# A change to a kernel

A Trainium2 kernel in raw Bass. Each change is traced through the code before it is run; then its result is given, and at the end why.

## The inputs

From the reference program:

~~~python
kernel_name = 'mk_adj_preln_d4_adj_r2_19f644'
~~~

The reference program's inputs, by name, type and shape:

~~~text
x: float32 [8, 1024, 128]
adj: int32 [8, 1024, 1024]
L0_gnn_W: float32 [256, 128]
L0_gnn_b: float32 [128]
L1_gnn_W: float32 [128, 128]
L1_gnn_a: float32 [256, 1]
L2_gnn_W: float32 [128, 128]
L2_gnn_a: float32 [32]
L2_gnn_bias: float32 [128]
L3_gnn_a_0: float32 [128, 1]
L3_gnn_a_1: float32 [128, 1]
L3_gnn_a_2: float32 [128, 1]
L3_gnn_a_3: float32 [128, 1]
~~~

## The kernel

This version passes the check below. Parts that the changes do not touch are left out, as marked.

~~~python
from contextlib import ExitStack
import concourse.bass as bass
from concourse import mybir
ALU = mybir.AluOpType
ACT = mybir.ActivationFunctionType
AX = mybir.AxisListType
F32 = mybir.dt.float32
BF16 = mybir.dt.bfloat16
I32 = mybir.dt.int32
U16 = mybir.dt.uint16
P = 128
EPS = 1e-5
FIRST = 25
HEADS = 8
KINDS = 4
NEG = -float(2 ** 66)
LOWEST = -3.0e38
SLOPE1, SLOPE2, SLOPE3 = 0.4, 0.2, 0.2
PAD = 16
def graph_layers(nc, x, adj, W0, b0, W1, a1, W2, a2, bias2, a3, out):
    B, N, D = x.shape
    T = N // P
    HALF = N // 2
# ... lines 24 to 30 stand in the diff
    GROUPS = ROWS // QUAD
    GROUPS2 = HEADS * T // QUAD
    SLOTS = 2 * HEADS
    A_H0, A_H1, A_PARTS1, A_MASK1, A_H2, A_PARTS2 = 0, 1, 2, 3, 3 + T // 2, 4 + T // 2
    A_S2, A_MASK2 = A_PARTS2 + 1, A_PARTS2 + 2
    A_BACK = A_MASK2 + HEADS * T // 2
    A_H3, A_L3 = A_BACK + 1, A_BACK + 2
# ... lines 38 to 40 left out
    B_MASK2 = B_U2 + HEADS // 2
    B_BACK = B_MASK2 + HEADS * T // 2
# ... lines 43 to 46 left out
    C_L2 = C_U2 + HEADS // 2
# ... lines 48 to 51 left out
    hrows = nc.dram_tensor("hrows", [B * STRIDE, D], F32, kind="Internal").ap()
    x_view = x.rearrange("b (t p) f -> b p t f", p=P)
# ... lines 54 to 58 left out
    with ExitStack() as ctx:
        def sb(name, shape, dt):
            return ctx.enter_context(nc.sbuf_tensor(name, shape, dt))
        def psum(name, shape, dt):
            return ctx.enter_context(nc.psum_tensor(name, shape, dt))
        def sem(name):
            return ctx.enter_context(nc.semaphore(name))
        identity = sb("identity", [P, P], F32)
        identity16 = sb("identity16", [P, P], BF16)
        ones = sb("ones", [P, P], F32)
        ones16 = sb("ones16", [P, 1], BF16)
        zeros = sb("zeros", [PAD, D], F32)
        countdown = sb("countdown", [P, N], U16)
        row_base = sb("row_base", [P, B], F32)
        w0_own = sb("w0_own", [D, D], F32)
        w0_agg = sb("w0_agg", [D, D], F32)
        b0_row = sb("b0_row", [1, D], F32)
        w1 = sb("w1", [D, D], F32)
        w2 = sb("w2", [D, D], F32)
        bias2_cols = sb("bias2_cols", [P, 2], F32)
        a3_cols = sb("a3_cols", [D, KINDS], F32)
        w1_a = sb("w1_a", [D, 2], F32)
        w2_a = sb("w2_a", [D, 2 * HEADS], F32)
        pick = sb("pick", [96, HEADS, P], BF16)
        xg = sb("xg", [P, T, D], F32)
        h = sb("h", [P, T, D], F32)
        hT = sb("hT", [D, N], F32)
        s = sb("s", [P, T, D], F32)
        adj_nat = sb("adj_nat", [P, 2, T, N], BF16)
        adj_turned = sb("adj_turned", [P, T, N], BF16)
        agg = sb("agg", [P, T, D], F32)
        U = sb("U", [P, HEADS, N], F32)
        W = sb("W", [P, SLOTS, N], F32)
        V = sb("V", [P, T, HEADS], F32)
# ... lines 93 to 98 left out
        adj_in = sb("adj_in", [P, 2, N], I32)
        key = sb("key", [P, N], F32)
        top = sb("top", [P, 8 * ROUNDS], F32)
        index = sb("index", [P, 2, FIRST], I32)
        near = sb("near", [P, FIRST, D], F32)
        near_max = sb("near_max", [P, D], F32)
        mask_rows = sb("mask_rows", [P, 2, N], BF16)
        mask_row = mask_rows[:, 0, :]
        su = sb("su", [P, T, HEADS], F32)
        rest = sb("rest", [P, T, HEADS], F32)
        parts = sb("parts", [P, T, 96], BF16)
        part_rows = sb("part_rows", [96, N], BF16)
        peak = sb("peak", [P, 8], F32)
        minus_max = sb("minus_max", [P, 8], F32)
        total = sb("total", [P, 8], F32)
        inv_total = sb("inv_total", [P, 8], F32)
        a1_all = agg[:, 0:2, :].rearrange("p a f -> p (a f)")
        a2_all = agg[:, 2, 0:2 * HID]
        s_now = sb("s_now", [P, D], F32)
        peak3 = sb("peak3", [P, 2], F32)
        minus_max3 = sb("minus_max3", [P, 2], F32)
        total3 = sb("total3", [P, 2], F32)
# ... lines 121 to 126 stand in the diff
        aggT = W[:, 7, :]
        gelu_out = W[:, 0, :]
        sums_turned = [W[:, 8 + q, :] for q in range(2)]
        probsT = [W[:, 4 + q, :].rearrange("p (t i) -> p t i", t=T) for q in range(2)]
        psA = psum("psA", [P, N], F32)
        psB = psum("psB", [P, N], F32)
# ... lines 133 to 140 stand in the diff
        out_stored = sem("out_stored")
        gathered = [sem(f"gathered{c}") for c in range(2)]
        zeroed = sem("zeroed")
        consts_made = sem("consts_made")
        cleared = sem("cleared")
        weights_made = sem("weights_made")
        first_var = sem("first_var")
        first_std = sem("first_std")
        first_scale = sem("first_scale")
        first_h = sem("first_h")
        var_ready = sem("var_ready")
        std_ready = sem("std_ready")
        scale_ready = sem("scale_ready")
        h_ready = sem("h_ready")
        hT_ready = sem("hT_ready")
        adj_nat_ready = sem("adj_nat_ready")
        adj_turned_ready = sem("adj_turned_ready")
# ... lines 158 to 163 stand in the diff
        B_full, B_free = sem("B_full"), sem("B_free")
        C_full, C_free = sem("C_full"), sem("C_free")
        O_full, O_free = sem("O_full"), sem("O_free")
        parts_ready = sem("parts_ready")
        part_rows_ready = sem("part_rows_ready")
        u_ready = sem("u_ready")
        masks_ready = sem("masks_ready")
# ... lines 171 to 188 left out
        passed = sem("passed")
        block = ctx.enter_context(nc.Block())
        @block.sync
        def _(sp):
            a1_row = a1.rearrange("n c -> (c n)")
            loads = [
                (w0_own[:], W0[0:D, :]), (w0_agg[:], W0[D:2 * D, :]),
                (b0_row[:], b0.rearrange("(c n) -> c n", c=1)),
                (w1[:], W1), (a1_all, a1_row.partition_broadcast(P)),
                (w2[:], W2), (a2_all, a2.partition_broadcast(P)),
            ]
# ... lines 200 to 227 stand in the diff
                sp.dma_start(h[:], hrows[bass.ds(b * STRIDE, N), :].rearrange("(t p) f -> p t f", p=P))\
                    .then_inc(h_loaded, 16)
            def graph(b, prep):
                if prep:
                    load_adj_tile(b + 1, 0)
                    load_adj_tile(b + 1, 1)
                sp.wait_ge(out_stored, b * 16 + 1)
                sp.sem_inc(passed, 1)
                load_x(b)
                if prep:
                    for t in range(2, T):
                        load_adj_tile(b + 1, t)
                    sp.wait_ge(O_full, b * O_USES + O_USES)
                    sp.sem_inc(passed, 1)
                    load_h(b + 1)
            load_h(0)
            sp.sem_inc(out_stored, 1)
            with sp.Fori(0, B - 1) as b:
                graph(b, True)
            graph(B - 1, False)
            sp.wait_ge(out_stored, B * 16 + 1)
        @block.gpsimd
        def _(pool):
            nc.gpsimd.memset(identity[:], 0.0).then_inc(zeroed, 1)
            nc.gpsimd.memset(identity16[:], 0.0).then_inc(zeroed, 1)
            nc.gpsimd.memset(zeros[:], 0.0).then_inc(zeroed, 1)
            nc.gpsimd.memset(ones[:], 1.0).then_inc(consts_made, 1)
            nc.gpsimd.memset(ones16[:], 1.0).then_inc(consts_made, 1)
            pool.wait_ge(zeroed, 3)
            for m in (identity, identity16):
                nc.gpsimd.affine_select(out=m[:], in_=m[:], compare_op=ALU.not_equal, fill=1.0, base=0,
                                        pattern=[[-1, P]], channel_multiplier=1).then_inc(consts_made, 1)
            nc.gpsimd.memset(bias2_cols[:], 0.0).then_inc(cleared, 1)
            nc.gpsimd.memset(parts[:], 0.0).then_inc(cleared, 1)
            nc.gpsimd.memset(pick[:], 0.0).then_inc(zeroed, 1)
            pool.wait_ge(zeroed, 4)
            for part in range(3):
                pool.wait_ge(consts_made, 4 + part)
                rows = pick[32 * part:32 * part + HEADS, :, :]
                nc.gpsimd.affine_select(out=rows, in_=rows, compare_op=ALU.not_equal, fill=1.0, base=0,
                                        pattern=[[-1, HEADS], [0, P]], channel_multiplier=1).then_inc(consts_made, 1)
            pool.wait_ge(consts_made, 7)
            nc.gpsimd.iota(countdown[:], pattern=[[-1, N]], base=N, channel_multiplier=0,
# ... lines 271 to 291 stand in the diff
            eng.wait_ge(adj_in_loaded[0], (b * (T // 2) + (i + (T - 1)) // 2) * 16)
            eng.wait_ge(adj_in_loaded[1], (b * (T // 2) + (i + (T - 2)) // 2) * 16)
        @block.vector
        def _(dve):
            def norm_stats(xv, ready, made, count, scaled):
                for t in range(T):
                    nc.vector.bn_stats(stats[:, t, :], xv[:, t, :])
                dve.drain()
                for t in range(T):
                    nc.vector.bn_aggr(mean_var[:, t, :], stats[:, t, :])
                dve.drain()
                nc.vector.tensor_scalar(var_eps[:], mean_var[:, :, 1], EPS, None, ALU.add).then_inc(ready, 1)
                dve.wait_ge(made, count)
                nc.vector.reciprocal(rstd[:], std[:])
# ... lines 306 to 333 stand in the diff
                nc.vector.scalar_tensor_tensor(out=key[:], in0=row, scalar=0.0, in1=countdown[:],
                                               op0=ALU.not_equal, op1=ALU.mult).then_inc(adj_keyed, 1)
            def list_round(r):
                dve.drain()
                nc.vector.max(out=top[:, 8 * r:8 * r + 8], in_=key[:])
                if r < ROUNDS - 1:
                    dve.drain()
                    nc.vector.match_replace(out=key[:], in_to_replace=top[:, 8 * r:8 * r + 8],
                                            in_values=key[:], imm_value=0.0)
            def list_index(b, dst):
                dve.drain()
                nc.vector.tensor_scalar(dst.rearrange("p a n -> p (a n)"), top[:, 0:FIRST], -1.0, row_base[:, bass.ds(b, 1)],
                                        ALU.mult, ALU.add).then_inc(index_ready, 1)
            def neighbour_list(b, t, q):
                wait_tile(dve, b, t, q)
                list_keys(adj_in[:, q:q + 1, :])
                for r in range(ROUNDS):
                    list_round(r)
                list_index(b, index[:, q:q + 1, :])
            def max_part(b, t, c):
                row = agg[:, bass.ds(t, 1), :].rearrange("p a f -> p (a f)")
                part = PARTS[c]
                size = len(part) * 16
                dve.drain()
                dve.wait_ge(gathered[c], b * (T * size) + t * size + size)
                nc.vector.reduce_max(row if c == 0 else near_max[:],
                                     near[:, part.start:part.stop, :].rearrange("p k f -> p f k"),
                                     AX.X).then_inc(near_used[c], 1)
                if c == 1:
                    dve.drain()
                    nc.vector.tensor_tensor(row, row, near_max[:], ALU.max).then_inc(agg_ready, 1)
# ... lines 365 to 374 stand in the diff
                dve.wait_ge(O_full, b * O_USES + o_use + 1)
                uv = acc[:, 0:2 * T * heads].rearrange("p (t c h) -> p t c h", t=T, c=2)
                u, v = uv[:, :, 0, :], uv[:, :, 1, :]
                nc.vector.tensor_scalar(V[:, :, 0:heads], v, 1.0 - slope, None, ALU.mult).then_inc(v_ready, 1)
                nc.vector.tensor_scalar(su[:, :, 0:heads], u, slope, None, ALU.mult)
                if layer == 2:
                    nc.vector.tensor_copy(many_kinds[:], acc[0:1, HALF:HALF + 1]).then_inc(many_kinds_ready, 1)
                dve.drain()
                dve.sem_inc(O_free, 1)
                src = su
                for part in range(3):
                    dst = parts[:, :, 32 * part:32 * part + heads]
                    last = nc.vector.tensor_copy(dst, src[:, :, 0:heads])
                    if part < 2:
                        dve.drain()
                        nc.vector.tensor_tensor(rest[:, :, 0:heads], src[:, :, 0:heads], dst, ALU.subtract)
                        dve.drain()
                        src = rest
                last.then_inc(parts_ready, 1)
            def score_row(b, n, slot, a_first, b_first):
# ... lines 395 to 398 left out
                dve.sem_inc(passed, 1)
                col = slot % 8
                nc.vector.tensor_tensor_reduce(out=W[:, slot, :], in0=W[:, slot, :], in1=ps[:], scale=1.0,
                                               scalar=LOWEST, op0=ALU.add, op1=ALU.max,
                                               accum_out=peak[:, col:col + 1]).then_inc(free, 1)
            def shifts(lo):
                nc.vector.tensor_scalar(minus_max[:, lo:lo + 4], peak[:, lo:lo + 4], -1.0, None,
# ... lines 406 to 412 stand in the diff
                dve.wait_ge(x_loaded, b * 16 + 16)
                dve.wait_ge(O_full, b * O_USES + O_L0 + 1)
                nc.vector.scalar_tensor_tensor(out=flat(xg[:]), in0=acc[:], scalar=0.0, in1=flat(xg[:]),
                                               op0=ALU.max, op1=ALU.add).then_inc(x_updated, 1)
                dve.wait_ge(x_updated, b * 4 + 1)
                dve.sem_inc(O_free, 1)
                normalise(b, 1)
                if prep:
                    wait_tile(dve, b + 1, 1, 1)
                    list_keys(adj_in[:, 1:2, :])
                    for r in range(ROUNDS - 1):
                        list_round(r)
                dve.drain()
                dve.wait_ge(C_full, b * C_USES + C_VALUES + 1)
                nc.vector.tensor_tensor(near_max[:], psC[:, 0:P], identity[:], ALU.mult)
                dve.drain()
                nc.vector.reduce_sum(squares[:], near_max[:], AX.X)
                dve.drain()
                nc.vector.tensor_tensor(beyond[:], squares[:], psC[:, P:P + 1], ALU.not_equal).then_inc(beyond_ready, 1)
                dve.drain()
                dve.sem_inc(C_free, 1)
                if prep:
                    list_round(ROUNDS - 1)
                    list_index(b + 1, index[:, 1:2, :])
                split_left(b, 1, SLOPE1, 1, O_V1)
                if prep:
                    max_part(b + 1, 0, 0)
                for g in range(2):
                    for jt in range(4 * g, 4 * g + 4):
# ... lines 442 to 446 left out
                        nc.vector.tensor_scalar(mask_rows[:, jt % 2, :], adj_turned[:, jt, :], 0.0, NEG,
                                                ALU.is_le, ALU.mult).then_inc(masks_ready, 1)
                        if jt >= 4 * g + 1:
                            score_row(b, jt, jt - 1, A_MASK1 + (jt - 1) // 2 + 1, B_MASK1 + (jt - 1) // 2 + 1)
                    if prep and g == 0:
                        max_part(b + 1, 0, 1)
                    jt = 4 * g + 3
                    score_row(b, jt + 1, jt, A_MASK1 + jt // 2 + 1, B_MASK1 + jt // 2 + 1)
                    dve.drain()
                    shifts(4 * g)
                def scale_s1(g):
                    dve.wait_ge(row_probs, b * ROWS + 4 * g + 4)
                    nc.vector.reciprocal(inv_total[:, 4 * g:4 * g + 4], total[:, 4 * g:4 * g + 4])
                    dve.drain()
                    for jt in range(4 * g, 4 * g + 4):
                        last = nc.vector.tensor_scalar(s[:, jt, :], s[:, jt, :], inv_total[:, jt:jt + 1], None,
                                                       ALU.mult)
# ... lines 464 to 466 left out
                for jt in range(T):
                    nc.vector.tensor_scalar(adj_turned[:, jt, :], adj_turned[:, jt, :], 0.0, NEG,
                                            ALU.is_equal, ALU.mult).then_inc(masks_ready, 1)
                scale_s1(1)
                if prep:
                    neighbour_list(b + 1, 2, 0)
                    neighbour_max(b + 1, 1)
# ... lines 474 to 477 left out
                if prep:
                    neighbour_list(b + 1, 3, 1)
                split_left(b, 2, SLOPE2, HEADS, O_V2)
                if prep:
                    neighbour_max(b + 1, 2)
                    neighbour_list(b + 1, 4, 0)
                dve.wait_ge(s_ready, b * 2 + 2)
                def scale_s(jt, lo):
                    dve.wait_ge(row_probs, b * ROWS + jt * HEADS + (T + lo + QUAD))
                    nc.vector.reciprocal(inv_total[:, lo:lo + 4], total[:, lo:lo + 4])
                    dve.drain()
                    dve.wait_ge(row_used, b * ROWS + jt * HEADS + (T + 8 + lo - QUAD))
                    cols = slice(lo * HID, (lo + 4) * HID)
                    nc.vector.tensor_tensor(
                        s_now[:, cols].rearrange("p (h e) -> p h e", h=4),
                        s[:, bass.ds(jt, 1), cols].rearrange("p a (h e) -> p (a h) e", h=4),
                        inv_total[:, lo:lo + 4].unsqueeze(2).to_broadcast([P, 4, HID]), ALU.mult).then_inc(s_scaled, 1)
                def next_list(i, step):
                    if not prep:
                        return
                    if step < 2:
                        max_part(b + 1, i + (T - 5), step)
                    elif step == 2:
                        wait_late_tile(dve, b + 1, i)
                        list_keys(adj_in[:, bass.ds((i + 1) % 2, 1), :])
                    elif step < 3 + ROUNDS:
                        list_round(step - 3)
                        if step == 2 + ROUNDS:
                            list_index(b + 1, index[:, bass.ds((i + 1) % 2, 1), :])
                def score_group(i, k, in_between):
                    jt, lo = i * 2 + k // 2, k % 2 * QUAD
                    for hd in range(lo, lo + QUAD):
                        score_row(b, jt * HEADS + (T + hd + 1), k % 4 * QUAD + hd % QUAD,
# ... lines 511 to 514 left out
                    dve.drain()
# ... lines 516 to 519 left out
                dve.sem_inc(passed, 1)
# ... lines 521 to 529 left out
                for q, (ps, full, count, free) in enumerate(((psA, A_full, b * A_USES + A_BACK + 1, A_free),
# ... lines 531 to 537 left out
                    dve.drain()
                    dve.sem_inc(free, 1)
                dve.sem_inc(x_updated, 1)
# ... lines 541 to 550 left out
                def select(it, q):
                    nat = adj_nat[:, bass.ds(b % 2, 1), bass.ds(it, 1), :].rearrange("p c a n -> p (c a n)")
                    dve.wait_ge(C_full, b * C_USES + it + (C_L3 - 1))
                    nc.vector.tensor_scalar(mask_row, nat, 1.0, NEG, ALU.not_equal, ALU.mult)
                    for k in range(1, KINDS):
                        nc.vector.tensor_scalar(kind_mask[:, k, :], nat, k + 1.0, None, ALU.is_equal)
                    dve.drain()
                    for k in range(KINDS):
# ... lines 559 to 561 left out
                        if k == 0:
                            nc.vector.tensor_tensor(W[:, q, :], ps[:], mask_row, ALU.add).then_inc(free, 1)
                        else:
                            dve.sem_inc(passed, 1)
                            nc.vector.copy_predicated(W[:, q, :], kind_mask[:, k, :], ps[:]).then_inc(free, 1)
                        dve.drain()
                    nc.vector.scalar_tensor_tensor(out=W[:, q, :], in0=W[:, q, :], scalar=SLOPE3, in1=W[:, q, :],
                                                   op0=ALU.mult, op1=ALU.max)
                    dve.drain()
                    nc.vector.reduce_max(peak3[:, q:q + 1], W[:, q, :], AX.X)
                    dve.drain()
                    nc.vector.tensor_scalar(minus_max3[:, q:q + 1], peak3[:, q:q + 1], -1.0, None,
                                            ALU.mult).then_inc(selected, 1)
                def finish_rows(it, q):
                    dve.wait_ge(probs3, b * T + it + 1)
                    nc.vector.reciprocal(inv_total3[:, q:q + 1], total3[:, q:q + 1])
                    dve.drain()
                    dve.wait_ge(O_full, b * O_USES + it + (O_L3 + 1))
                    xt = xg[:, bass.ds(it, 1), :].rearrange("p a f -> p (a f)")
                    nc.vector.scalar_tensor_tensor(out=xt, in0=acc[:, q * HALF:q * HALF + D], scalar=inv_total3[:, q:q + 1],
                                                   in1=xt, op0=ALU.mult, op1=ALU.add).then_inc(O_free, 1)
                def prepare_single(it, half, q):
                    nat = adj_nat[:, bass.ds(b % 2, 1), bass.ds(it, 1), :].rearrange("p c a n -> p (c a n)")
                    full, count = ((A_full, b * A_USES + half + A_L3), (B_full, b * B_USES + half + B_L3))[q]
                    dve.wait_ge(full, count)
                    nc.vector.tensor_scalar(mask_rows[:, q, :], nat, 1.0, NEG, ALU.not_equal, ALU.mult)
                    nc.vector.tensor_scalar(scaledT[:, q, 0, :], hT[:, bass.ds(it * P, P)], a3_cols[:, 0:1], None,
                                            ALU.mult)
                    dve.drain()
                    dve.sem_inc(left_scaled, 1)
                def single_row(it, half, q):
# ... lines 593 to 596 left out
                    dve.sem_inc(passed, 1)
                    nc.vector.tensor_tensor_reduce(out=W[:, q, :], in0=W[:, q, :], in1=ps[:], scale=1.0,
                                                   scalar=LOWEST, op0=ALU.add, op1=ALU.max,
                                                   accum_out=peak3[:, q:q + 1]).then_inc(free, 1)
                    dve.drain()
                    nc.vector.tensor_scalar(minus_max3[:, q:q + 1], peak3[:, q:q + 1], -SLOPE3, None,
                                            ALU.mult).then_inc(selected, 1)
                dve.wait_ge(many_kinds_ready, b + 1)
                dve.sem_inc(passed, 1)
                kinds = dve.value_load(many_kinds[0:1, 0:1], min_val=0, max_val=P)
                with dve.If(kinds == 0):
# ... lines 608 to 610 left out
                    with dve.Fori(0, T // 2 - 1) as pair:
                        it = pair * 2
                        prepare_single(it + 2, pair + 1, 0)
                        single_row(it + 1, pair, 1)
                        finish_rows(it, 0)
                        prepare_single(it + 3, pair + 1, 1)
                        single_row(it + 2, pair + 1, 0)
                        finish_rows(it + 1, 1)
                    single_row(T - 1, T // 2 - 1, 1)
                    if prep:
                        neighbour_max(b + 1, T - 1)
                    finish_rows(T - 2, 0)
                    finish_rows(T - 1, 1)
                    dve.drain()
                    for count in (A_full, A_free, B_full, B_free):
                        dve.sem_inc(count, 2 * T - T // 2)
                with dve.Else():
# ... lines 628 to 630 left out
                    with dve.Fori(0, T // 2 - 1) as pair:
                        it = pair * 2
# ... lines 633 to 639 left out
                    if prep:
                        neighbour_max(b + 1, T - 1)
                    finish_rows(T - 2, 0)
                    finish_rows(T - 1, 1)
                    dve.drain()
                nc.vector.memset(peak[:, 0:1], 0.0).then_inc(x_updated, 1)
            with dve.Fori(0, B - 1) as b:
                graph(b, True)
# ... lines 648 to 654 stand in the diff
                for t in range(T):
                    last = nc.scalar.activation(U[:, b, t * D:(t + 1) * D], W[:, b, t * D:(t + 1) * D], ACT.Relu,
                                                bias=minus_mean[:, t:t + 1], scale=rstd[:, t:t + 1])
                last.then_inc(first_h, 1)
            def take_adj(b, t, q):
                wait_tile(act, b, t, q)
                copy_adj(b, t, adj_in[:, q, :])
            def copy_adj(b, t, tile):
# ... lines 663 to 669 stand in the diff
                    nc.scalar.copy(dst, src).then_inc(ready, 1)
                    act.wait_ge(ready, ready_count)
                    act.sem_inc(free, 1)
                def turn_adj(jt):
                    ps, full, free, uses = ((psB, B_full, B_free, B_USES), (psC, C_full, C_free, C_USES))[jt % 2]
                    turn(full, b * uses + adj_use(jt) + 1, ps[:], adj_turned[:, jt, :], free,
                         adj_turned_ready, b * T + jt + 1)
# ... lines 677 to 694 left out
                def relus(n, slots, slope, u, v_col):
                    for slot in slots:
                        nc.scalar.activation(W[:, slot, :], u(slot), ACT.Relu, bias=v_col(slot),
                                             scale=(1.0 - slope) / slope).then_inc(row_relu, 1)
                def probabilities(group, slots):
                    act.wait_ge(shift_ready, b * GROUPS + group)
                    for slot in slots:
                        col = slot % 8
                        nc.scalar.activation(W[:, slot, :], W[:, slot, :], ACT.Exp, bias=minus_max[:, col:col + 1],
                                             accum_out=total[:, col:col + 1]).then_inc(row_probs, 1)
# ... lines 705 to 715 left out
                turn(B_full, b * B_USES + B_U1 + 1, psB[:], U[:, 0, :], B_free, u_ready, b * (1 + HEADS) + 1)
                act.wait_ge(v_ready, b * 2 + 1)
                relus(0, range(0, T), SLOPE1, lambda q: U[:, 0, :], lambda q: V[:, q, 0:1])
# ... lines 719 to 724 left out
                nc.scalar.activation(gelu_out, acc[:], ACT.Gelu).then_inc(gelu_ready, 1)
                act.wait_ge(gelu_ready, b + 1)
                act.sem_inc(O_free, 1)
# ... lines 728 to 731 left out
                for hd in range(HEADS):
                    ps, full, free, count = ((psB, B_full, B_free, b * B_USES + B_U2 + (hd // 2 + 1)),
                                             (psC, C_full, C_free, b * C_USES + C_U2 + (hd // 2 + 1)))[hd % 2]
                    turn(full, count, ps[:], U[:, hd, :], free, u_ready, b * (1 + HEADS) + (hd + 2))
                turn(A_full, b * A_USES + A_S2 + 1, psA[:], flat(s[:]), A_free, s_ready, b * 2 + 2)
                act.wait_ge(v_ready, b * 2 + 2)
                act.sem_inc(passed, 1)
# ... lines 739 to 742 left out
                def group_relus(i, k):
                    jt, lo = i * 2 + k // 2, k % 2 * QUAD
                    act.wait_ge(row_used, b * ROWS + jt * HEADS + (lo + QUAD))
                    relus(0, group_slots(k), SLOPE2, lambda slot: U[:, slot % HEADS, :],
                          lambda slot: V[:, bass.ds(jt, 1), slot % HEADS:slot % HEADS + 1].rearrange("p a e -> p (a e)"))
                group_relus(0, 0)
                act.sem_inc(passed, 1)
                with act.Fori(0, GROUPS2 // 4 - 1) as i:
# ... lines 751 to 753 left out
                    if prep:
                        wait_late_tile(act, b + 1, i)
                        act.sem_inc(passed, 1)
                        copy_adj(b + 1, i + (T - 3), adj_in[:, bass.ds((i + 1) % 2, 1), :].rearrange("p a n -> p (a n)"))
# ... lines 758 to 762 left out
                for q, (ps, full, count, free) in enumerate(((acc, O_full, b * O_USES + O_L2 + 1, O_free),
# ... lines 764 to 768 left out
                    act.sem_inc(free, 1)
                normalise(3, A_H3)
                def probabilities3(it, q, scale):
                    act.wait_ge(selected, b * T + it + 1)
                    nc.scalar.activation(W[:, q, :], W[:, q, :], ACT.Exp, bias=minus_max3[:, q:q + 1], scale=scale,
# ... lines 774 to 778 left out
                def single_relu(it, half, q):
# ... lines 780 to 783 left out
                    nc.scalar.activation(W[:, q, :], ps[:], ACT.Relu, scale=(1.0 - SLOPE3) / SLOPE3).then_inc(relu3, 1)
                act.wait_ge(many_kinds_ready, b + 1)
                act.sem_inc(passed, 1)
                kinds = act.value_load(many_kinds[0:1, 0:1], min_val=0, max_val=P)
                with act.If(kinds == 0):
# ... lines 789 to 791 left out
                    with act.Fori(0, T // 2 - 1) as pair:
                        it = pair * 2
                        turn_probabilities(it, 0)
                        probabilities3(it + 1, 1, SLOPE3)
                        single_relu(it + 2, pair + 1, 0)
                        turn_probabilities(it + 1, 1)
                        probabilities3(it + 2, 0, SLOPE3)
                        single_relu(it + 3, pair + 1, 1)
# ... lines 800 to 802 left out
                with act.Else():
                    act.sem_inc(relu3, T)
                    with act.Fori(0, T // 2) as pair:
                        for q in range(2):
                            probabilities3(pair * 2 + q, q, 1.0)
                            turn_probabilities(pair * 2 + q, q)
                act.wait_ge(x_updated, b * 4 + 4)
                act.sem_inc(passed, 1)
                act.dma_start(out_view[b], xg[:]).then_inc(out_stored, 16)
            with act.Fori(0, B - 1) as b:
                graph(b, True)
            graph(B - 1, False)
        @block.tensor
        def _(pe):
            for free in (A_free, B_free, C_free, O_free):
# ... lines 818 to 827 stand in the diff
                last.then_inc(full, 1)
            def start_sums(acc, row):
                for t in range(T):
                    mm(acc[:, t * D:(t + 1) * D], ones[0:1, :], row, t * D % HALF == 0, False)
            def graph(b):
                def turn_adj(jt):
                    ps, full, free, uses = ((psB, B_full, B_free, B_USES), (psC, C_full, C_free, C_USES))[jt % 2]
                    pe.wait_ge(free, b * uses + adj_use(jt) + 1)
                    for it in range(T):
                        tile = adj_nat[:, bass.ds(b % 2, 1), it, jt * P:(jt + 1) * P].rearrange("p c n -> p (c n)")
                        last = mm(ps[:, it * P:(it + 1) * P], tile, identity16[:])
# ... lines 839 to 845 left out
                pe.wait_ge(agg_ready, b * T + T)
# ... lines 847 to 850 left out
                start_sums(acc, b0_row[:])
                for t in range(T):
                    mm(acc[:, t * D:(t + 1) * D], hT[:, t * P:(t + 1) * P], w0_own[:], False, False)
                pe.wait_ge(aggT_ready, b + 1)
                for t in range(T):
                    last = mm(acc[:, t * D:(t + 1) * D], aggT[:, t * P:(t + 1) * P], w0_agg[:], False, False)
# ... lines 857 to 867 left out
                def spread(ps, rep, full):
                    for c in range(2):
                        last = mm(ps[:, c * HALF:(c + 1) * HALF], rep, hT[:, c * HALF:(c + 1) * HALF])
                    last.then_inc(full, 1)
                def split_rows(a_use, layer):
                    pe.wait_ge(parts_ready, b * 2 + layer)
                    pe.wait_ge(A_free, b * A_USES + a_use + 1)
                    dst = psA[0:96, 0:HALF].bitcast(BF16)
                    for t in range(T):
                        last = nc.tensor.transpose(dst[:, t * P:(t + 1) * P], parts[:, t, :], identity16[:])
                    last.then_inc(A_full, 1)
                    pe.wait_ge(part_rows_ready, b * 2 + layer)
                def spread_parts(ps, hd, full):
                    for c in range(2):
                        last = mm(ps[:, c * HALF:(c + 1) * HALF], pick[:, hd, :], part_rows[:, c * HALF:(c + 1) * HALF])
                    last.then_inc(full, 1)
                def masked_left(ps, hd, mask, full):
                    for c in range(2):
                        cols = slice(c * HALF, (c + 1) * HALF)
                        mm(ps[:, cols], pick[:, hd, :], part_rows[:, cols], True, False)
                    for c in range(2):
                        cols = slice(c * HALF, (c + 1) * HALF)
                        last = mm(ps[:, cols], identity16[:], mask(cols), False, True)
                    last.then_inc(full, 1)
                def project(ps, weight, full):
                    n = weight.shape[1]
                    for t in range(T):
                        last = mm(ps[:, t * n:(t + 1) * n], hT[:, t * P:(t + 1) * P], weight)
                    last.then_inc(full, 1)
                pe.wait_ge(C_free, b * C_USES + C_VALUES + 1)
                mm(psC[:, 0:P], ones[0:1, :], zeros[0:1, :], True, False)
                pe.sem_inc(passed, 1)
                with pe.Fori(0, T) as jt:
                    for it in range(T):
                        tile = adj_nat[:, bass.ds(b % 2, 1), it, bass.ds(jt * P, P)].rearrange("p c n -> p (c n)")
                        mm(psC[:, 0:P], tile, tile, False, False)
                        last = mm(psC[:, P:P + 1], tile, ones16[:], False, False)
                    last.then_inc(values_summed, 1)
                pe.wait_ge(values_summed, b * T + T)
                pe.sem_inc(C_full, 1)
                turn_h(1, A_H1)
                pe.wait_ge(O_free, b * O_USES + O_V1 + 1)
                project(acc, w1_a[:], O_full)
# ... lines 911 to 915 left out
                def masks1(jt):
# ... lines 917 to 920 left out
                    masked_left(ps, 0, lambda cols: mask_rows[:, jt % 2, cols], full)
# ... lines 922 to 939 left out
                pe.sem_inc(O_full, 1)
# ... lines 941 to 958 left out
                pe.sem_inc(passed, 1)
                def masks(i, k, pair):
                    jt, lo = i * 2 + k // 2, k % 2 * QUAD + pair
                    for hd in range(lo, lo + 2):
                        ps, full, free, uses, first = ((psA, A_full, A_free, A_USES, A_MASK2),
                                                       (psB, B_full, B_free, B_USES, B_MASK2))[hd % 2]
                        pe.wait_ge(free, b * uses + jt * (HEADS // 2) + (first + hd // 2 + 1))
                        masked_left(ps, hd, lambda cols: adj_turned[:, bass.ds(jt, 1), cols]
                                    .rearrange("p a n -> p (a n)"), full)
                def sums(i, k, pair):
                    if pair == 0:
                        pe.wait_ge(s_scaled, b * GROUPS + i * 4 + (k + 3))
                    dst = (acc, psC)[k % 2]
                    for q in range(pair, pair + 2):
                        hd = k % 2 * QUAD + q
# ... lines 974 to 985 left out
                pe.sem_inc(passed, 1)
# ... lines 987 to 996 left out
                pe.sem_inc(O_full, 1)
                pe.sem_inc(C_full, 1)
# ... lines 999 to 1022 left out
                def single_scores(it, half, q):
# ... lines 1024 to 1027 left out
                    for c in range(2):
                        cols = slice(c * HALF, (c + 1) * HALF)
                        mm(ps[:, cols], scaledT[:, q, 0, :], hT[:, cols], True, False)
                    for c in range(2):
                        cols = slice(c * HALF, (c + 1) * HALF)
# ... lines 1033 to 1035 left out
                pe.sem_inc(passed, 1)
# ... lines 1037 to 1075 left out
~~~

## The check

Each version is built for the chip and then run in the instruction-level simulator with its race detector on. The run must end, and the outputs must be finite and agree with the reference within bounds. A version can fail by a data race, a semaphore race, a deadlock, NaN or inf, wrong values, a read of memory that it has not written, or a refusal by the build. The simulator fills memory that was never written with NaN and refuses most reads of bytes that still belong to an earlier tile. The race detector takes semaphore waits and drains, with what follows from them, as order. Queue order serves between TensorE's matmuls and transposes, except in the row-tile case below; on another engine it does not order a compute instruction's write after an earlier compute instruction's read, whatever the distance. It also counts as data races, when nothing orders them, two engines on one PSUM bank and 32-partition quadrant, reads included; two matmuls from different row tiles of one tiling mode into one bank and quadrant; and two Pool instructions in which different Q7 cores both read or both write the same 16 partitions, the cores being counted from each operand's start partition. A wait on an engine's compute instruction covers its earlier compute instructions. Most reads of SBUF or PSUM bytes last written under another tensor's name are refused, padding included.

## Change 1, to the kernel above

~~~diff
--- before.py
+++ after.py
@@ -24,7 +24,7 @@
     HID = D // HEADS
     STRIDE = N + PAD
     ROUNDS = -(-FIRST // 8)
-    PARTS = (range(0, (FIRST + 1) // 2), range((FIRST + 1) // 2, FIRST))
+    PARTS = (range(0, 16), range(16, FIRST))
     LOADS = 7 + HEADS + KINDS
     QUAD = 4
     ROWS = T + HEADS * T
@@ -121,6 +121,7 @@
         inv_total3 = sb("inv_total3", [P, 2], F32)
         squares = sb("squares", [P, 1], F32)
         beyond = sb("beyond", [P, 1], F32)
+        long_lists = sb("long_lists", [1, T], I32)
         many_kinds = sb("many_kinds", [1, 1], I32)
         scaledT = U[:, 0, :].rearrange("p (q k i) -> p q k i", q=2, k=KINDS)
         kind_mask = U[:, 1:3, :].rearrange("p a n -> p (a n)").bitcast(U16).rearrange("p (k n) -> p k n", k=KINDS)
@@ -133,8 +134,10 @@
         psC = psum("psC", [P, N], F32)
         acc = psum("acc", [P, N], F32)
         consts_loaded = sem("consts_loaded")
-        all_x_loaded = sem("all_x_loaded")
-        rows_stored = sem("rows_stored")
+        first_x_loaded = sem("first_x_loaded")
+        other_x_loaded = sem("other_x_loaded")
+        first_rows_stored = sem("first_rows_stored")
+        other_rows_stored = sem("other_rows_stored")
         x_loaded = sem("x_loaded")
         h_loaded = sem("h_loaded")
         adj_in_loaded = [sem(f"adj_in_loaded{q}") for q in range(2)]
@@ -158,6 +161,9 @@
         adj_keyed = sem("adj_keyed")
         near_used = [sem(f"near_used{c}") for c in range(2)]
         index_ready = sem("index_ready")
+        round_ready = sem("round_ready")
+        long_summed = sem("long_summed")
+        long_ready = sem("long_ready")
         agg_ready = sem("agg_ready")
         aggT_ready = sem("aggT_ready")
         A_full, A_free = sem("A_full"), sem("A_free")
@@ -200,28 +206,36 @@
             loads += [(bias2_cols[32 * (hd % QUAD):32 * (hd % QUAD) + HID, hd // QUAD:hd // QUAD + 1],
                        bias2.rearrange("(n c) -> n c", c=1)[hd * HID:(hd + 1) * HID, :]) for hd in range(HEADS)]
             loads += [(a3_cols[:, k:k + 1], a3[k]) for k in range(KINDS)]
-            sp.wait_ge(cleared, 2)
-            for b in range(B):
-                sp.dma_start(W[:, b, :].rearrange("p (t f) -> p t f", t=T), x_view[b]).then_inc(all_x_loaded, 16)
-            for dst, src in loads:
-                sp.dma_start(dst, src).then_inc(consts_loaded, 16)
             def load_adj_tile(b, t):
                 if not isinstance(b, int) or b * T + t >= 2:
                     sp.wait_ge(adj_keyed, b * T + (t - 1))
                     sp.wait_ge(adj_nat_ready, b * T + (t - 1))
                 sp.dma_start(adj_in[:, t % 2, :], adj[b, t * P:(t + 1) * P, :]).then_inc(adj_in_loaded[t % 2], 16)
+            def stage_x(b, loaded):
+                sp.dma_start(W[:, b, :].rearrange("p (t f) -> p t f", t=T), x_view[b]).then_inc(loaded, 16)
+            def store_rows(b, stored):
+                sp.wait_ge(first_h, b + 1)
+                sp.dma_start(hrows[b * STRIDE:b * STRIDE + N, :].rearrange("(t p) f -> p t f", p=P),
+                             U[:, b, :].rearrange("p (t f) -> p t f", t=T)).then_inc(stored, 16)
+            stage_x(0, first_x_loaded)
             load_adj_tile(0, 0)
             load_adj_tile(0, 1)
-            sp.wait_ge(first_h, B)
-            for b in range(B):
-                sp.dma_start(hrows[b * STRIDE:b * STRIDE + N, :].rearrange("(t p) f -> p t f", p=P),
-                             U[:, b, :].rearrange("p (t f) -> p t f", t=T)).then_inc(rows_stored, 16)
+            sp.wait_ge(cleared, 2)
+            for dst, src in loads:
+                sp.dma_start(dst, src).then_inc(consts_loaded, 16)
+            for b in range(1, B):
+                stage_x(b, other_x_loaded)
+            store_rows(0, first_rows_stored)
             sp.wait_ge(zeroed, 3)
             for b in range(B):
-                sp.dma_start(hrows[b * STRIDE + N:(b + 1) * STRIDE, :], zeros[:]).then_inc(rows_stored, 16)
+                sp.dma_start(hrows[b * STRIDE + N:(b + 1) * STRIDE, :], zeros[:]).then_inc(first_rows_stored, 16)
             for t in range(2, T):
                 load_adj_tile(0, t)
-            sp.wait_ge(rows_stored, 2 * B * 16)
+                store_rows(t - 1, other_rows_stored)
+            for b in range(T - 1, B):
+                store_rows(b, other_rows_stored)
+            sp.wait_ge(first_rows_stored, (1 + B) * 16)
+            sp.wait_ge(other_rows_stored, (B - 1) * 16)
             def load_x(b):
                 sp.dma_start(xg[:], x_view[b]).then_inc(x_loaded, 16)
             def load_h(b):
@@ -271,21 +285,35 @@
                            allow_small_or_imprecise_dtypes=True).then_inc(consts_made, 1)
             nc.gpsimd.iota(row_base[:], pattern=[[STRIDE, B]], base=N, channel_multiplier=0,
                            allow_small_or_imprecise_dtypes=True).then_inc(consts_made, 1)
-            pool.wait_ge(rows_stored, 2 * B * 16)
+            pool.wait_ge(first_rows_stored, (1 + B) * 16)
             for c in range(2):
                 pool.sem_inc(near_used[c], 1)
-            with pool.Fori(0, B * T // 2) as pair:
+            def gather_part(n, q, c):
+                pool.wait_ge(near_used[c], n + 1)
+                pool.sem_inc(passed, 1)
+                for k in PARTS[c]:
+                    nc.gpsimd.indirect_dma_start(
+                        out=near[:, k, :], out_offset=None, in_=hrows,
+                        in_offset=bass.IndirectOffsetOnAxis(ap=index[:, q, k:k + 1], axis=0)
+                    ).then_inc(gathered[c], 16)
+            with pool.Fori(0, T // 2) as pair:
                 for q in range(2):
                     n = pair * 2 + q
                     pool.wait_ge(index_ready, n + 1)
-                    for c, part in enumerate(PARTS):
-                        pool.wait_ge(near_used[c], n + 1)
-                        pool.sem_inc(passed, 1)
-                        for k in part:
-                            nc.gpsimd.indirect_dma_start(
-                                out=near[:, k, :], out_offset=None, in_=hrows,
-                                in_offset=bass.IndirectOffsetOnAxis(ap=index[:, q, k:k + 1], axis=0)
-                            ).then_inc(gathered[c], 16)
+                    gather_part(n, q, 0)
+                    long = pool.value_load(long_lists[0:1, bass.ds(n, 1)], min_val=0, max_val=P * N)
+                    with pool.If(long > 0):
+                        gather_part(n, q, 1)
+                    with pool.Else():
+                        pool.sem_inc(gathered[1], 16 * len(PARTS[1]))
+            pool.wait_ge(other_rows_stored, (B - 1) * 16)
+            pool.sem_inc(passed, 1)
+            with pool.Fori(T // 2, B * T // 2) as pair:
+                for q in range(2):
+                    n = pair * 2 + q
+                    pool.wait_ge(index_ready, n + 1)
+                    gather_part(n, q, 0)
+                    gather_part(n, q, 1)
         def wait_tile(eng, b, t, q):
             eng.wait_ge(adj_in_loaded[q], b * (16 * T // 2) + (t - q) * 8 + 16)
         def wait_late_tile(eng, b, i):
@@ -306,28 +334,13 @@
                 dve.drain()
                 nc.vector.scalar_tensor_tensor(out=minus_mean[:], in0=mean_var[:, :, 0], scalar=-1.0,
                                                in1=rstd[:], op0=ALU.mult, op1=ALU.mult).then_inc(scaled, 1)
-            for b in range(B):
-                dve.wait_ge(all_x_loaded, B * 16)
+            def first_stats(b):
                 if b:
+                    dve.wait_ge(other_x_loaded, (B - 1) * 16)
                     dve.wait_ge(first_h, b)
+                else:
+                    dve.wait_ge(first_x_loaded, 16)
                 norm_stats(W[:, b, :].rearrange("p (t f) -> p t f", t=T), first_var, first_std, b + 1, first_scale)
-            dve.wait_ge(consts_loaded, LOADS * 16)
-            dve.wait_ge(consts_made, 9)
-            for col, a_part in ((w1_a[:, 0:1], a1_all[:, 0:D]), (w1_a[:, 1:2], a1_all[:, D:2 * D])):
-                nc.vector.tensor_tensor(key[:, 0:D], w1[:], a_part, ALU.mult)
-                dve.drain()
-                nc.vector.reduce_sum(col, key[:, 0:D], AX.X)
-                dve.drain()
-            for cols, a_part in ((w2_a[:, 0:HEADS], a2_all[:, 0:HID]),
-                                 (w2_a[:, HEADS:2 * HEADS], a2_all[:, HID:2 * HID])):
-                prod = key[:, 0:D].rearrange("p (h e) -> p h e", h=HEADS)
-                for hd in range(HEADS):
-                    nc.vector.tensor_tensor(prod[:, hd, :], w2[:, hd * HID:(hd + 1) * HID], a_part, ALU.mult)
-                dve.drain()
-                nc.vector.reduce_sum(cols, prod, AX.X)
-                dve.drain()
-            dve.drain()
-            nc.vector.memset(peak[:], 0.0).then_inc(weights_made, 1)
             def list_keys(tile):
                 dve.sem_inc(passed, 1)
                 row = tile.rearrange("p a n -> p (a n)")
@@ -365,10 +378,61 @@
             def neighbour_max(b, t):
                 max_part(b, t, 0)
                 max_part(b, t, 1)
-            neighbour_list(0, 0, 0)
+            def first_list(t):
+                q = t % 2
+                wait_tile(dve, 0, t, q)
+                list_keys(adj_in[:, q:q + 1, :])
+                list_round(0)
+                list_round(1)
+                dve.drain()
+                dve.sem_inc(round_ready, 1)
+                dve.wait_ge(long_summed, t + 1)
+                nc.vector.tensor_copy(long_lists[0:1, t:t + 1], acc[0:1, t:t + 1]).then_inc(long_ready, 1)
+                dve.wait_ge(long_ready, t + 1)
+                long = dve.value_load(long_lists[0:1, t:t + 1], min_val=0, max_val=P * N)
+                with dve.If(long > 0):
+                    list_round(2)
+                    list_round(3)
+                with dve.Else():
+                    nc.vector.memset(top[:, 16:8 * ROUNDS], 0.0)
+                list_index(0, index[:, q:q + 1, :])
+                return long
+            def first_max(t, long):
+                max_part(0, t, 0)
+                with dve.If(long > 0):
+                    max_part(0, t, 1)
+                with dve.Else():
+                    dve.drain()
+                    dve.sem_inc(near_used[1], 1)
+                    dve.sem_inc(agg_ready, 1)
+            first_stats(0)
+            dve.wait_ge(consts_made, 9)
+            long = first_list(0)
+            dve.wait_ge(consts_loaded, LOADS * 16)
+            dve.wait_ge(consts_made, 9)
+            for col, a_part in ((w1_a[:, 0:1], a1_all[:, 0:D]), (w1_a[:, 1:2], a1_all[:, D:2 * D])):
+                nc.vector.tensor_tensor(key[:, 0:D], w1[:], a_part, ALU.mult)
+                dve.drain()
+                nc.vector.reduce_sum(col, key[:, 0:D], AX.X)
+                dve.drain()
+            for cols, a_part in ((w2_a[:, 0:HEADS], a2_all[:, 0:HID]),
+                                 (w2_a[:, HEADS:2 * HEADS], a2_all[:, HID:2 * HID])):
+                prod = key[:, 0:D].rearrange("p (h e) -> p h e", h=HEADS)
+                for hd in range(HEADS):
+                    nc.vector.tensor_tensor(prod[:, hd, :], w2[:, hd * HID:(hd + 1) * HID], a_part, ALU.mult)
+                dve.drain()
+                nc.vector.reduce_sum(cols, prod, AX.X)
+                dve.drain()
+            dve.drain()
+            nc.vector.memset(peak[:], 0.0).then_inc(weights_made, 1)
             for t in range(1, T):
-                neighbour_list(0, t, t % 2)
-                neighbour_max(0, t - 1)
+                first_stats(t)
+                before, long = long, first_list(t)
+                first_max(t - 1, before)
+            for b in range(T, B):
+                first_stats(b)
+            first_max(T - 1, long)
+            dve.wait_ge(other_rows_stored, (B - 1) * 16)
             def normalise(b, layer):
                 norm_stats(xg[:], var_ready, std_ready, b * 3 + layer, scale_ready)
             def split_left(b, layer, slope, heads, o_use):
@@ -406,7 +470,6 @@
                                         ALU.mult).then_inc(shift_ready, 1)
             def update_x(src, b, layer):
                 nc.vector.tensor_tensor(flat(xg[:]), src, flat(xg[:]), ALU.add).then_inc(x_updated, 1)
-            neighbour_max(0, T - 1)
             def graph(b, prep):
                 if prep:
                     neighbour_list(b + 1, 0, 0)
@@ -648,7 +711,7 @@
             graph(B - 1, False)
         @block.scalar
         def _(act):
-            for b in range(B):
+            def first_normalise(b):
                 act.wait_ge(first_var, b + 1)
                 nc.scalar.activation(std[:], var_eps[:], ACT.Sqrt).then_inc(first_std, 1)
                 act.wait_ge(first_scale, b + 1)
@@ -663,7 +726,11 @@
                 dst = adj_nat[:, bass.ds(b % 2, 1), bass.ds(t, 1), :].rearrange("p c a n -> p (c a n)")
                 nc.scalar.copy(dst, tile).then_inc(adj_nat_ready, 1)
             for t in range(T):
+                first_normalise(t)
                 take_adj(0, t, t % 2)
+            for b in range(T, B):
+                first_normalise(b)
+            act.wait_ge(other_rows_stored, (B - 1) * 16)
             def graph(b, prep):
                 def turn(full, count, src, dst, free, ready, ready_count):
                     act.wait_ge(full, count)
@@ -818,10 +885,13 @@
                 pe.sem_inc(free, 1)
             pe.wait_ge(consts_made, 9)
             pe.sem_inc(row_used, 8)
+            def mm(dst, lhsT, rhs, start=True, stop=True):
+                return nc.tensor.matmul(dst, lhsT, rhs, start=start, stop=stop, skip_group_check=True)
+            for t in range(T):
+                pe.wait_ge(round_ready, t + 1)
+                mm(acc[0:1, t:t + 1], top[:, 15:16], ones[:, 0:1]).then_inc(long_summed, 1)
             pe.wait_ge(weights_made, 1)
             pe.wait_ge(consts_loaded, LOADS * 16)
-            def mm(dst, lhsT, rhs, start=True, stop=True):
-                return nc.tensor.matmul(dst, lhsT, rhs, start=start, stop=stop, skip_group_check=True)
             def turn_tiles(dst, src, full):
                 for t in range(T):
                     last = nc.tensor.transpose(dst[:, t * P:(t + 1) * P], src(t), identity[:])
~~~

### Trace

1. Hunks in order.
- PARTS goes from 13 and 12 slots to `range(0, 16)` and `range(16, FIRST)`, so 16 and 9 slots of `near`; `gathered[c]` counts per tile become 256 and 144.
- New buffer `long_lists` [1, T] I32.
- `all_x_loaded` and `rows_stored` split into first and other; new `round_ready`, `long_summed`, `long_ready`.
- SP: x 0 and two adj tiles first, then constants, other x, row stores interleaved with adj tiles.
- Pool: `gather_part`; tiles of graph 0 choose by `long_lists`, later tiles gather both parts.
- DVE: `first_stats`, `first_list`, `first_max`; weight products moved after list 0.
- `neighbour_max(0, T - 1)` removed before `graph`.
- ACT: `first_normalise` interleaved with `take_adj`.
- PE: `mm` moved up; T one-column fp32 matmuls from `top[:, 15:16]` into `acc[0:1, t:t+1]`.

2. Shapes. Four PSUM tensors of [P, N] F32 fit 16 KiB a partition at N = 1024, T = 8; this size also suits the `T - 5` and `T - 3` offsets. `U[:, b]` has 8 slots, so B is at most 8. Does `first_stats(t)` for t to 7 need B = 8? Yes; a smaller B would index past `x_view`. With B = 8 the stores are row 0, then t = 2..7 gives rows 1..6, then `range(7, 8)` gives row 7: each once. `first_rows_stored` gets 1 + 8 DMAs and `other_rows_stored` 7, as waited. The waits take the total, so the shared-semaphore warning of the Trainium skill's DMA page does not bite.

3. Are values right when a tile is short? Keys run from N down to 1, zero for no edge. `top[:, 15:16]` is the 16th key; the sum over partitions is zero only if no row has 16 neighbours. Then `memset(top[:, 16:8 * ROUNDS], 0.0)` makes indices 16..24 equal `row_base`, a padding row. Slot 15 is already a zero row in every partition, so part 0 contains the zero that part 1 would contribute. `first_max` omits part 1 without changing the maximum. `near_max` is not read there.

4. The matmul. lhsT is [128, 1] F32, rhs `ones[:, 0:1]`, output one PSUM word; both are in SBUF and `ones` is behind `consts_made` 9. `top` 8..15 is written by round 1, then `dve.drain()` and `round_ready`. Sums stay below 128 x 1024, within `max_val=P * N`. The DVE copy from PSUM to I32 has the form of the existing `many_kinds` copy and writes SBUF. `long_ready` precedes `value_load`.

5. Bank order on `acc`. Matmul t+1 waits `round_ready` t + 2, raised after DVE waited `long_ready` t + 1, so its read of column t is complete. After t = 7 the PE reaches `start_sums(acc, ...)` only behind `agg_ready` 8, which DVE raises after list 7. No collision; lines 847 to 850 are left out but cannot precede that wait.

6. DVE neighbours. Does the weight block overwrite `key` while list 0 uses it? `list_index` begins with a drain after the last round, so the match_replace is done. `memset` of top 16..31 follows the earlier `list_index` by several drains. The a1/a2 rows live in `agg[:, 0:3]`; the first `max_part` comes after the weight block's drains. `first_stats(b)` waits `first_h` b before rewriting rstd and minus_mean. These close.

7. Startup cycle? DVE list 0 needs adj tile 0, constants and PE matmul 0. SP's `store_rows(0)` needs `first_h` 1, which ACT gives after `first_stats(0)`. Tile 2 needs `adj_keyed` 1 and `adj_nat_ready` 1. `store_rows(1)` needs `first_h` 2, from `first_stats(1)`, which precedes list 1. Middle trip t = 4: tile 4 waits keyed 3 and store 2 waited `first_h` 3 from `first_stats(2)`, which needs `first_max(0)`. That needs gathers on row 0 and padding, already queued. Last: tile 7 waits keyed 6, list 5's keys done. PE waits `weights_made` only after all T matmuls, and DVE asks nothing else of PE in the meantime. No cycle.

8. Index reuse. List t writes `index[:, t % 2]`; iteration t-1 ended with `first_max(t - 2)`, which waited `gathered[0]` and, when long, `gathered[1]`. A short tile never reads columns 16..24. Pool's read of `long_lists` follows `index_ready` n + 1, later on DVE than the write.

9. Counts on the short path. Pool `sem_inc(gathered[1], 144)`; DVE adds one to `near_used[1]` and `agg_ready`. After eight tiles `gathered[1]` is 1152, and graph 1 tile 0 waits 1152 + 144. `near_used[1]` is 1 + 8 = 9, and n = 8 waits 9. Consistent.

10. Mixed tiles: can the Else increment meet an earlier wait? Take tile 0 long, tile 1 short. Pool issues nine part-1 gathers for n = 0. For n = 1 it waits `index_ready` 2 and `near_used[0]` 2, raised by the reduction of part 0, then adds 144 to `gathered[1]` with nothing waiting on the nine. DVE's wait for 144 in `max_part(0, 0, 1)` could then pass on that increment. This is a real hole, but only for a long tile followed by a short one in graph 0. All-short tiles never wait on it there; all-long tiles use DMA increments only, each next part behind `near_used[1]`. Short then long needs all 288. The inputs are not printed, so whether such a pair occurs is not shown.

11. DRAM order. Gathers for graph 0 read rows `N - key`, 0..N inclusive, in hrows, while SP stores rows of graphs 1..7 at `b * STRIDE` onward: disjoint bytes. Row N is padding under `first_rows_stored`. Graph 1 gathers start behind `other_rows_stored`. Would the detector take `in_=hrows` as the whole tensor? The bytes actually indexed are disjoint; the Trainium skill does not say, so a residual risk remains.

12. Reuse of U and W. ACT, DVE and SP all wait `other_rows_stored` before the graph body, so the stores from `U[:, b]` have read. `stage_x(0)` before `cleared` touches only W, which Pool does not clear.

13. Weighing: the riskiest access is the Else increment of `gathered[1]`, which needs a long-to-short pair. The split at 16 suggests lists mostly short, on which no printed wait is met early. Second comes the whole-tensor reading of the gathers. Deadlock, values and PSUM order close; in particular `long_ready` and `agg_ready` close the new use of `acc`. The forecast is a pass, with a semaphore race as the main alternative.

Verdict before the run: it passes the check (chance of passing: 64 in 100).

### Result

The version failed with a semaphore race.

~~~text
SemaphoreRace: Pool (I-479) increments semaphore 111:gathered1 from 144 to 288 and is not ordered after DVE (I-827)'s wait for it >= 144, which can be met by Pool (I-353) (incremented it to 16), Pool (I-356) (incremented it to 32), Pool (I-359) (incremented it to 48), Pool (I-362) (incremented it to 64), Pool (I-365) (incremented it to 80), Pool (I-368) (incremented it to 96), Pool (I-371) (incremented it to 112), Pool (I-374) (incremented it to 128), Pool (I-377) (incremented it to 144) and also by this update: on hardware the wait may pass after either.
~~~

## Trying a fix

Step 10 found this: I-479 is Pool's `Else` increment, adding 144 for n = 1 while DVE I-827's wait for 144 still counts the nine gathers of n = 0, I-353 to I-377. The repair needs the `near_used[1]` wait that `gather_part` already makes.

~~~diff
--- before.py
+++ after.py
@@ -306,4 +306,5 @@
                         gather_part(n, q, 1)
                     with pool.Else():
+                        pool.wait_ge(near_used[1], n + 1)
                         pool.sem_inc(gathered[1], 16 * len(PARTS[1]))
             pool.wait_ge(other_rows_stored, (B - 1) * 16)
~~~

`near_used[1]` reaches n + 1 only after DVE finished tile n - 1, past its wait on `gathered[1]`, so the added 144 cannot meet that wait. DVE's increment for tile n may precede Pool's new wait, but it follows the increments counted there. No cycle arises: tile n - 1 needs only increments already queued. A later fault hidden by the early stop, such as the whole-tensor view of `hrows`, remains the risk. Chance of passing: 80 in 100.

The patched version stopped with an error in the simulator.

~~~text
RuntimeError: Attempt to update semaphore #111 gathered1 but it's being used by a software dma
~~~

### A second try, on top of the first

The first cause was right and the race is gone; a second fault that it hid now shows. The message names `gathered1` and no instruction. The only printed plain update of it is `pool.sem_inc(gathered[1], 16 * len(PARTS[1]))` in the change's `Else`; every other increment comes from Pool's indirect DMAs, nine per long tile. The simulator refuses an engine's update of a semaphore that software DMAs use, so no wait before that line can mend it. The short path must leave `gathered[1]` alone, yet the number of long tiles is known only at run time. One semaphore per tile of graph 0, filled only by a long tile's gathers and awaited at 144 only then, needs no filling up. `gathered[1]` then starts in graph 1, so its waits drop by T * 144 = 1152.

~~~diff
--- before.py
+++ after.py
@@ -144,4 +144,5 @@
         out_stored = sem("out_stored")
         gathered = [sem(f"gathered{c}") for c in range(2)]
+        first_gathered = [sem(f"first_gathered{t}") for t in range(T)]
         zeroed = sem("zeroed")
         consts_made = sem("consts_made")
@@ -289,5 +290,5 @@
             for c in range(2):
                 pool.sem_inc(near_used[c], 1)
-            def gather_part(n, q, c):
+            def gather_part(n, q, c, done):
                 pool.wait_ge(near_used[c], n + 1)
                 pool.sem_inc(passed, 1)
@@ -296,16 +297,13 @@
                         out=near[:, k, :], out_offset=None, in_=hrows,
                         in_offset=bass.IndirectOffsetOnAxis(ap=index[:, q, k:k + 1], axis=0)
-                    ).then_inc(gathered[c], 16)
-            with pool.Fori(0, T // 2) as pair:
-                for q in range(2):
-                    n = pair * 2 + q
-                    pool.wait_ge(index_ready, n + 1)
-                    gather_part(n, q, 0)
-                    long = pool.value_load(long_lists[0:1, bass.ds(n, 1)], min_val=0, max_val=P * N)
-                    with pool.If(long > 0):
-                        gather_part(n, q, 1)
-                    with pool.Else():
-                        pool.wait_ge(near_used[1], n + 1)
-                        pool.sem_inc(gathered[1], 16 * len(PARTS[1]))
+                    ).then_inc(done, 16)
+            for n in range(T):
+                pool.wait_ge(index_ready, n + 1)
+                gather_part(n, n % 2, 0, gathered[0])
+                long = pool.value_load(long_lists[0:1, n:n + 1], min_val=0, max_val=P * N)
+                with pool.If(long > 0):
+                    gather_part(n, n % 2, 1, first_gathered[n])
+                with pool.Else():
+                    pool.sem_inc(passed, 1)
             pool.wait_ge(other_rows_stored, (B - 1) * 16)
             pool.sem_inc(passed, 1)
@@ -314,6 +312,6 @@
                     n = pair * 2 + q
                     pool.wait_ge(index_ready, n + 1)
-                    gather_part(n, q, 0)
-                    gather_part(n, q, 1)
+                    gather_part(n, q, 0, gathered[0])
+                    gather_part(n, q, 1, gathered[1])
         def wait_tile(eng, b, t, q):
             eng.wait_ge(adj_in_loaded[q], b * (16 * T // 2) + (t - q) * 8 + 16)
@@ -370,5 +368,8 @@
                 size = len(part) * 16
                 dve.drain()
-                dve.wait_ge(gathered[c], b * (T * size) + t * size + size)
+                if c == 1 and isinstance(b, int):
+                    dve.wait_ge(first_gathered[t], size)
+                else:
+                    dve.wait_ge(gathered[c], b * (T * size) + t * size + (size - c * T * size))
                 nc.vector.reduce_max(row if c == 0 else near_max[:],
                                      near[:, part.start:part.stop, :].rearrange("p k f -> p f k"),
~~~

Only DMAs now increment `gathered[1]` and the new semaphores. Graph 1 tile 0 waits 1152 + 144 - 1152 = 144, met by its nine gathers, and the next nine stand behind `near_used[1]`, which still reaches 9 after graph 0. New risks are T more semaphores, Pool's unrolled tiles with their value registers, and the negative constant, which `load_adj_tile` already uses. The whole-tensor view of `hrows` remains untested. Chance of passing: 77 in 100.

The patched version passed the check.

The run confirms that both faults are gone in the simulator; the patched version was not run on a chip. It cures the fault: DVE's part-1 wait on a long tile of graph 0 now counts only that tile's own gathers, and a short tile still skips part 1. It gives up Pool's loop over graph 0, now written out T times, and takes T more semaphores. The second try's "nine per long tile" holds for graph 0 alone: from graph 1 on, every tile gathers both parts.

## Why change 1 failed

An increment that a wait does not count, but that could also meet it, must be ordered after that wait, or after the increments it counts. Before the change, Pool's wait on `near_used[1]` before each tile's part-1 gathers gave this order, and DMAs alone fed `gathered[1]`. Second rule, from the simulator's refusal: a semaphore that software DMAs use takes no plain update.

A chip would be exposed to the race: the Trainium skill's DMA page makes only the full increment proof of landing, so `reduce_max` could read too soon.

The trace in hindsight. Step 10 described the race, and step 13 set it aside with "The split at 16 suggests lists mostly short, on which no printed wait is met early". That assumed an input density nobody had checked, and "mostly short" does not exclude one long tile before a short one. The code allows such a pair: it tests each tile at run time, one row with 16 neighbours makes a tile long, and lists are capped at `FIRST = 25`, above 16.

Step 9 closed with "Consistent" on totals alone. Totals do not show who supplies an increment before a given wait, nor whether the simulator accepts a plain update of a semaphore that software DMAs use. The trace did not raise that second question.

Step 2 has a wrong detail that did not affect the verdict. A smaller B would not index past `x_view`, which in the printed lines only `stage_x` and `load_x` index, both below B; `first_stats(t)` would read slots of `W` that were never staged.

Step 11's doubt over `in_=hrows` is settled for this check: the patched version keeps that operand and passes.

Step 12 passes over one slot: the store from `U[:, 0]` counts on `first_rows_stored`, not on `other_rows_stored`. Pool waits for `first_rows_stored` before any gather, and DVE's waits on `gathered[0]` carry that order on, so the verdict does not turn on it.

To carry over. When a branch replaces DMA completions on a semaphore with one bulk increment, check that the semaphore may take a plain update at all, and that the increment is ordered after the consumer's previous wait, or after the increments which that wait counts, for every sequence of branch outcomes; matching totals show neither.
